# A change to a kernel

A Trainium2 kernel in Tile for eight cores. Each change is traced through the code before it is run; then its result is given, and at the end why.

## The inputs

From the reference program:

~~~python
kernel_name = 'mk_decoder_postln_d1_seqx_r4_7a6ce6'
~~~

The reference program's inputs, by name, type and shape, before any split over the cores:

~~~text
x: bfloat16 [4, 512, 256]
ctx_1024: bfloat16 [4, 512, 256]
L0_attn_Wq: bfloat16 [256, 256]
L0_attn_bq: bfloat16 [256]
L0_attn_Wk: bfloat16 [256, 256]
L0_attn_bk: bfloat16 [256]
L0_attn_Wv: bfloat16 [256, 256]
L0_attn_bv: bfloat16 [256]
L0_attn_Wo: bfloat16 [256, 256]
L0_attn_bo: bfloat16 [256]
L0_xattn_Wq: bfloat16 [256, 256]
L0_xattn_bq: bfloat16 [256]
L0_xattn_Wk: bfloat16 [256, 256]
L0_xattn_bk: bfloat16 [256]
L0_xattn_Wv: bfloat16 [256, 256]
L0_xattn_bv: bfloat16 [256]
L0_xattn_Wo: bfloat16 [256, 256]
L0_xattn_bo: bfloat16 [256]
L0_ffn_gate_w: bfloat16 [256, 8]
L0_ffn_gate_b: bfloat16 [8]
L0_ffn_w1: bfloat16 [8, 256, 1024]
L0_ffn_b1: bfloat16 [8, 1024]
L0_ffn_w2: bfloat16 [8, 1024, 256]
L0_ffn_b2: bfloat16 [8, 256]
L0_ffn_ws1: bfloat16 [256, 1024]
L0_ffn_bs1: bfloat16 [1024]
L0_ffn_ws2: bfloat16 [1024, 256]
L0_ffn_bs2: bfloat16 [256]
~~~

## The kernel

This version passes the check below.

~~~python
import ml_dtypes
import numpy as np
from contextlib import ExitStack
import concourse.bass as bass
from concourse import mybir
from concourse.libnrt import PhysicalAddress, get_dma_mask_from_physical, logical_to_physical_core_id
F32 = mybir.dt.float32
BF = mybir.dt.bfloat16
U32 = mybir.dt.uint32
AF = mybir.ActivationFunctionType
ALU = mybir.AluOpType
AX = mybir.AxisListType
PE = mybir.EngineType.PE
ACT = mybir.EngineType.Activation
SP = mybir.EngineType.SP
DVE = mybir.EngineType.DVE
POOL = mybir.EngineType.Pool
NEG = -1e30
def input_shard_spec():
    return {
        "x": (("core_a", "core_b"), None, None),
        "ctx_1024": (("core_a", "core_b"), None, None),
    }
def _const_ident():
    return np.eye(128, dtype=np.float32).astype(ml_dtypes.bfloat16)
def _const_bf():
    k = np.arange(128)[:, None]
    q = np.arange(128)[None, :]
    utri = (k <= q).astype(np.float32)
    ones = np.ones((128, 128), np.float32)
    iota = np.tile(np.arange(1, 129, dtype=np.float32)[None, :], (128, 1))
    iota8 = np.tile(np.arange(8, dtype=np.float32)[None, :], (128, 1))
    even = ((np.arange(128) // 16) % 2 == 0).astype(np.float32)[:, None]
    return np.concatenate([utri, ones, iota, iota8, even, 1.0 - even], axis=1).astype(ml_dtypes.bfloat16)
def _const_mask():
    m = np.zeros((2, 128, 4, 256), np.float32)
    p = np.arange(128)
    for h in range(2):
        for t in range(2):
            qpos = ((3 - t) if h else t) * 128 + p
            for kb in range(4):
                kpos = kb * 128 + p
                m[h, :, kb, t * 128:(t + 1) * 128] = np.where(kpos[:, None] > qpos[None, :], NEG, 0.0)
    return m.reshape(2, 128, 1024).astype(ml_dtypes.bfloat16)
def kernel(tc, ins, outs):
    nc = tc.nc
    out = outs[0]
    V, S, T, G, P = nc.vector, nc.scalar, nc.tensor, nc.gpsimd, nc.sync
    id_d = nc.inline_tensor(_const_ident(), name="cident")
    cb_d = nc.inline_tensor(_const_bf(), name="cbf")
    cm_d = nc.inline_tensor(_const_mask(), name="cmask")
    with ExitStack() as es:
        sb = es.enter_context(tc.sbuf_pool(name="sb", bufs=1))
        wk = es.enter_context(tc.sbuf_pool(name="wk", bufs=2))
        order = ExitStack()
        es.enter_context(order)
        order.enter_context(tc.manual_schedule(engines={PE, ACT, SP}))
        pools = ExitStack()
        cur = {}
        def phase(name, n_big, n_sm):
            pools.close()
            cur["p"] = pools.enter_context(tc.psum_pool(name=name, bufs=1, reuse_waits="tile"))
            cur["n"] = (n_big, n_sm)
        def sm(name, dt=F32):
            return cur["p"].tile([128, 512 if dt is F32 else 1024], dt, name=name, tag="sm", bufs=cur["n"][1])
        def big(name):
            return cur["p"].tile([128, 2, 512], F32, name=name, tag="big", bufs=cur["n"][0])
        phase("psA", 0, 8)
        x = ins["x"]
        ctx = ins["ctx_1024"]
        def wview(key):
            return ins[key].rearrange("(c p) n -> p c n", p=128)
        def wtile(nm):
            return sb.tile([128, 2, 256], BF, name=nm)
        zz = sb.tile([128, 512], BF, name="zz")
        V.memset(zz[:], 0.0)
        def warm(n, w=512, tile=None):
            pz = sm("pz") if tile is None else tile
            for _ in range(n):
                T.matmul(pz[:, 0:w], lhsT=zz[:, 0:128], rhs=zz[:, 0:w], start=True, stop=True, skip_group_check=True)
        warm(8)
        xs = sb.tile([128, 4, 256], BF, name="xs")
        P.dma_start(out=xs[:], in_=x[0, :, :].rearrange("(t p) n -> p t n", p=128))
        ident = sb.tile([128, 128], BF, name="ident")
        S.dma_start(out=ident[:], in_=id_d[:, :])
        wk1, wq1, wv1, wo1 = wtile("wk1"), wtile("wq1"), wtile("wv1"), wtile("wo1")
        S.dma_start(out=wq1[:], in_=wview("L0_attn_Wq"))
        S.dma_start(out=wk1[:], in_=wview("L0_attn_Wk"))
        S.preload_act_table_set("natural_log_exp_and_others")
        brow1 = sb.tile([6, 128], BF, name="brow1")
        def brow_load(i):
            key = ("L0_attn_bk", "L0_attn_bq", "L0_attn_bv")[i]
            P.dma_start(out=brow1[2 * i:2 * i + 2, :], in_=ins[key].rearrange("(a b) -> a b", b=128))
        brow_load(1)
        brow_load(0)
        h_t = T.partition_id() % 2
        h_g = G.partition_id() % 2
        mask = sb.tile([128, 4, 256], BF, name="mask")
        G.dma_start(out=mask[:], in_=cm_d[bass.ds(h_g, 1), :, :].rearrange("a p (k n) -> (a p) k n", k=4))
        P.dma_start(out=wv1[:], in_=wview("L0_attn_Wv"))
        brow_load(2)
        P.dma_start(out=wo1[:], in_=wview("L0_attn_Wo"))
        cs = sb.tile([128, 4, 256], BF, name="cs")
        P.dma_start(out=cs[:], in_=ctx[0, :, :].rearrange("(t p) n -> p t n", p=128))
        cb = sb.tile([128, 394], BF, name="cb")
        utri = cb[:, 0:128]
        ones = cb[:, 128:256]
        iota = cb[:, 256:384]
        iota8 = cb[:, 384:392]
        xw = sb.tile([128, 4, 2, 256], BF, name="xw")
        for i, key in enumerate(("L0_xattn_Wk", "L0_xattn_Wv", "L0_xattn_Wq", "L0_xattn_Wo")):
            P.dma_start(out=xw[:, i], in_=wview(key))
            if i == 1:
                P.dma_start(out=cb[:], in_=cb_d[:, :])
        brow2 = sb.tile([76, 128], BF, name="brow2")
        r = 0
        brofs = {}
        for key, n in (("L0_xattn_bk", 2), ("L0_xattn_bq", 2), ("L0_ffn_bs1", 8)):
            G.dma_start(out=brow2[r:r + n, :], in_=ins[key].rearrange("(a b) -> a b", b=128))
            brofs[key] = r
            r += n
        G.dma_start(out=brow2[r:r + 64, :], in_=ins["L0_ffn_b1"].rearrange("e (a b) -> (e a) b", b=128))
        brofs["L0_ffn_b1"] = r
        nb2 = r + 64
        xo = sb.tile([128, 2, 256], BF, name="xo")
        for t in range(2):
            G.dma_start(out=xo[:, t, :], in_=x[0, bass.ds(h_g * ((3 - 2 * t) * 128) + t * 128, 128), :])
        bo_b = sb.tile([128, 256], BF, name="bo_b")
        G.dma_start(out=bo_b[:], in_=ins["L0_attn_bo"].rearrange("(a n) -> a n", a=1).to_broadcast([128, 256]))
        orow = sb.tile([1, 3 * 256 + 8], BF, name="orow")
        for i, key in enumerate(("L0_xattn_bv", "L0_xattn_bo", "L0_ffn_bs2")):
            G.dma_start(out=orow[:, i * 256:(i + 1) * 256], in_=ins[key].rearrange("(a b) -> a b", a=1))
        G.dma_start(out=orow[:, 768:776], in_=ins["L0_ffn_gate_b"].rearrange("(a b) -> a b", a=1))
        gw = sb.tile([128, 2, 8], BF, name="gw")
        P.dma_start(out=gw[:], in_=wview("L0_ffn_gate_w"))
        b2 = sb.tile([8, 256], BF, name="b2")
        P.dma_start(out=b2[:], in_=ins["L0_ffn_b2"][:, :])
        ws1 = sb.tile([128, 2, 1024], BF, name="ws1")
        ws2 = sb.tile([128, 8, 256], BF, name="ws2")
        w1 = []
        w2 = []
        def moe_weight_loads(after):
            V.tensor_copy(out=ws1[0:1, 0, 0:1], in_=after)
            P.dma_start(out=ws1[:], in_=wview("L0_ffn_ws1"))
            P.dma_start(out=ws2[:], in_=ins["L0_ffn_ws2"].rearrange("(m p) n -> p m n", p=128))
            for e2 in range(4):
                a = sb.tile([128, 2, 2, 1024], BF, name=f"w1_{e2}")
                P.dma_start(out=a[:], in_=ins["L0_ffn_w1"][2 * e2:2 * e2 + 2].rearrange("e (c p) n -> p e c n", p=128))
                b = sb.tile([128, 2, 8, 256], BF, name=f"w2_{e2}")
                P.dma_start(out=b[:], in_=ins["L0_ffn_w2"][2 * e2:2 * e2 + 2].rearrange("e (m p) n -> p e m n", p=128))
                w1.extend([a[:, 0], a[:, 1]])
                w2.extend([b[:, 0], b[:, 1]])
        eps = sb.tile([128, 1], F32, name="eps")
        V.memset(eps[:], 1e-5)
        recv = sb.tile([128, 2, 2, 4, 256], BF, name="recv")
        V.memset(recv[:], 0.0)
        VE = sb.tile([128, 4, 257], BF, name="VE")
        V.memset(VE[:, :, 256:257], 1.0)
        V2 = sb.tile([128, 3, 16, 17], BF, name="V2")
        V.memset(V2[:, :, :, 16:17], 1.0)
        eo = sb.tile([128, 2], F32, name="eo")
        V.tensor_copy(out=eo[:], in_=cb[:, 392:394])
        xob = sb.tile([128, 2, 256], F32, name="xob")
        G.tensor_tensor(out=xob[:], in0=xo[:], in1=bo_b[:].unsqueeze(1).to_broadcast([128, 2, 256]), op=ALU.add)
        xT = sb.tile([128, 2, 512], BF, name="xT")
        for c in range(2):
            pt = sm("pt_x", BF)
            for t in range(4):
                T.transpose(pt[:, t * 128:(t + 1) * 128], xs[:, t, c * 128:(c + 1) * 128], ident[:])
            (S.copy if c else V.tensor_copy)(out=xT[:, c, :], in_=pt[:, 0:512])
        bcol1 = sb.tile([128, 6], F32, name="bcol1")
        pt = sm("pt_b1", BF)
        T.transpose(pt[:, 0:6], brow1[:, :], ident[0:6, 0:6])
        V.tensor_copy(out=bcol1[:], in_=pt[:, 0:6])
        KT = sb.tile([128, 2, 512], BF, name="KT")
        QT = sb.tile([128, 2, 256], BF, name="QT")
        VT = sb.tile([128, 2, 512], BF, name="VT")
        def proj512(w, dst, b0):
            for m in range(2):
                pk = sm("pk")
                for c in range(2):
                    T.matmul(pk[:], lhsT=w[:, c, m * 128:(m + 1) * 128], rhs=xT[:, c, :], start=c == 0, stop=c == 1)
                if m == 0:
                    V.tensor_scalar(out=dst[:, 0, :], in0=pk[:], scalar1=bcol1[:, b0:b0 + 1], scalar2=None, op0=ALU.add)
                else:
                    S.activation(out=dst[:, 1, :], in_=pk[:], func=AF.Identity, bias=bcol1[:, b0 + 1:b0 + 2])
        def blk(t):
            return h_t * ((3 - 2 * t) * 128) + t * 128
        for m in range(2):
            pq = sm("pq")
            for t in range(2):
                for c in range(2):
                    T.matmul(pq[:, t * 128:(t + 1) * 128], lhsT=wq1[:, c, m * 128:(m + 1) * 128],
                             rhs=xT[:, c, bass.ds(blk(t), 128)], start=c == 0, stop=c == 1)
            if m == 0:
                V.tensor_scalar(out=QT[:, 0, :], in0=pq[:, 0:256], scalar1=bcol1[:, 2:3], scalar2=None, op0=ALU.add)
            else:
                S.activation(out=QT[:, 1, :], in_=pq[:, 0:256], func=AF.Identity, bias=bcol1[:, 3:4])
        proj512(wk1, KT, 0)
        proj512(wv1, VT, 4)
        PT = sb.tile([128, 4, 256], BF, name="PT")
        for kb in range(4):
            if kb % 2 == 0:
                sc = sm("sc")
            o = sc[:, (kb % 2) * 256:(kb % 2) * 256 + 256]
            for m in range(2):
                T.matmul(o, lhsT=KT[:, m, kb * 128:(kb + 1) * 128], rhs=QT[:, m, :], start=m == 0, stop=False)
            T.matmul(o, lhsT=ident[:], rhs=mask[:, kb, :], start=False, stop=True)
            if kb % 2:
                S.activation(out=PT[:, kb - 1:kb + 1, :].rearrange("p k n -> p (k n)"), in_=sc[:], func=AF.Exp,
                             scale=1.0 / 16)
        cT = sb.tile([128, 2, 384], BF, name="cT")
        xwT = sb.tile([128, 4, 2, 256], BF, name="xwT")
        K2 = [sb.tile([128, 2, 384], BF, name=f"K2_{par}") for par in range(2)]
        bcol = sb.tile([128, nb2], F32, name="bcol")
        def bc(key, i):
            o = brofs[key] + i
            return bcol[:, o:o + 1]
        def xw_transpose(i, eng, later=False):
            pt = sm("pt_w", BF)
            for ec in range(2):
                for fc in range(2):
                    o = ec * 256 + fc * 128
                    T.transpose(pt[:, o:o + 128], xw[:, i, fc, ec * 128:(ec + 1) * 128], ident[:])
            def evac():
                (V.tensor_copy if eng is V else S.copy)(out=xwT[:, i].rearrange("p c n -> p (c n)"), in_=pt[:, 0:512])
            if later:
                return evac
            evac()
        for t in range(4):
            if t % 2 == 0:
                pv = sm("pv2")
            o = pv[:, (t % 2) * 256:(t % 2) * 256 + 256]
            for m in range(2):
                T.matmul(o, lhsT=VT[:, m, t * 128:(t + 1) * 128], rhs=wo1[:, m, :], start=m == 0, stop=m == 1)
            if t % 2:
                (S.copy if t == 3 else V.tensor_copy)(out=VE[:, t - 1:t + 1, 0:256],
                                                      in_=pv[:].rearrange("p (t n) -> p t n", t=2))
        for c in range(2):
            pt = sm("pt_c", BF)
            for t in range(3):
                T.transpose(pt[:, t * 128:(t + 1) * 128],
                            cs[:].rearrange("p t n -> p (t n)")[:, bass.ds(2 * blk(t) + c * 128, 128)], ident[:])
            V.tensor_copy(out=cT[:, c, :], in_=pt[:, 0:384])
        def ln_moments(xin, pfx):
            st = wk.tile([128, 6], F32, name="st", tag=f"st{pfx}")
            V.bn_stats(out=st[:], in_=xin)
            mv = wk.tile([128, 2], F32, name="mv", tag=f"mv{pfx}")
            V.bn_aggr(out=mv[:], in_=st[:])
            return mv
        def ln_rstd(mv, pfx):
            ln = wk.tile([128, 1], F32, name="ln", tag=f"ln{pfx}")
            S.activation(out=ln[:], in_=mv[:, 1:2], func=AF.Ln, bias=eps[:])
            rs = wk.tile([128, 1], F32, name="rs", tag=f"rs{pfx}")
            S.activation(out=rs[:], in_=ln[:], func=AF.Exp, scale=-0.5)
            return rs
        def ln_stats(xin, pfx):
            mv = ln_moments(xin, pfx)
            return mv, ln_rstd(mv, pfx)
        def ln_apply(eng, o, xin, mv, rs):
            eng.tensor_scalar(out=o, in0=xin, scalar1=mv[:, 0:1], scalar2=rs[:], op0=ALU.subtract, op1=ALU.mult)
        x1f = sb.tile([128, 2, 256], F32, name="x1f")
        x1l = sb.tile([128, 2, 256], BF, name="x1l")
        x1b = sb.tile([128, 2, 256], BF, name="x1b")
        rsum = sb.tile([128, 66], F32, name="rsum")
        def self_pv(probs):
            po = sm("po")
            for k in range(4):
                T.matmul(po[:, 0:257], lhsT=probs(k), rhs=VE[:, k, :], start=k == 0, stop=k == 3)
            return po
        def self_norm(q, po, ri, eng):
            xp, mv = self_moments([po], [ri], [q])[0]
            self_apply(q, xp, mv, ln_rstd(mv, "a"), eng)
        def self_moments(po, ri, qs):
            n = range(len(po))
            xp = [wk.tile([128, 256], F32, name="xp") for i in n]
            st = [wk.tile([128, 6], F32, name="st", tag="sta") for i in n]
            mv = [wk.tile([128, 2], F32, name="mv", tag="mva") for i in n]
            for i in n:
                V.reciprocal(out=ri[i], in_=po[i][:, 256:257])
            for i, q in zip(n, qs):
                V.scalar_tensor_tensor(out=xp[i][:], in0=po[i][:, 0:256], scalar=ri[i], in1=xob[:, q, :], op0=ALU.mult,
                                       op1=ALU.add)
            for i in n:
                V.bn_stats(out=st[i][:], in_=xp[i][:])
            for i in n:
                V.bn_aggr(out=mv[i][:], in_=st[i][:])
            return list(zip(xp, mv))
        def self_apply(q, xp, mv, rs, eng):
            ln_apply(V, x1b[:, q, :], xp[:], mv, rs)
            ln_apply(eng, x1f[:, q, :], xp[:], mv, rs)
            eng.tensor_tensor(out=x1l[:, q, :], in0=x1f[:, q, :], in1=x1b[:, q, :], op=ALU.subtract)
        def k2_proj(m):
            pk = sm("pk2")
            for c in range(2):
                T.matmul(pk[:, 0:384], lhsT=xwT[:, 0, c, m * 128:(m + 1) * 128], rhs=cT[:, c, :], start=c == 0, stop=c == 1)
            return pk
        def k2_evac(m, pk):
            for par in range(2):
                S.activation(out=K2[par][:, m, :], in_=pk[:, 0:384], func=AF.Identity, scale=eo[:, par:par + 1],
                             bias=bkeo[:, 2 * par + m:2 * par + m + 1])
        order.close()
        order.enter_context(tc.manual_schedule(engines={PE, ACT, SP, DVE}))
        xw_transpose(0, V)
        xw_transpose(1, S)
        pt = sm("pt_b", BF)
        T.transpose(pt[:, 0:nb2], brow2[:, :], ident[0:nb2, 0:nb2])
        V.tensor_copy(out=bcol[:], in_=pt[:, 0:nb2])
        assert brofs["L0_xattn_bk"] == 0
        pos = [self_pv(lambda k, q=q: PT[:, k, q * 128:(q + 1) * 128]) for q in range(2)]
        moe_weight_loads(bcol[0:1, 0:1])
        xw_transpose(2, S)
        pk2 = [k2_proj(0), k2_proj(1)]
        xw3_evac = xw_transpose(3, V, later=True)
        xm = self_moments(pos, [rsum[:, 64 + q:65 + q] for q in range(2)], range(2))
        bkeo = sb.tile([128, 4], F32, name="bkeo")
        for par in range(2):
            V.tensor_scalar(out=bkeo[:, 2 * par:2 * par + 2], in0=bcol[:, 0:2], scalar1=eo[:, par:par + 1], scalar2=None,
                            op0=ALU.mult)
        rs1 = [ln_rstd(mv, "a") for _, mv in xm]
        for q in range(2):
            self_apply(q, *xm[q], rs1[q], G)
        for m in range(2):
            k2_evac(m, pk2[m])
        pv3 = [sm("pv3"), sm("pv3")]
        def v2_proj(t):
            o = pv3[t // 2][:, (t % 2) * 256:(t % 2) * 256 + 256]
            for c in range(2):
                T.matmul(o, lhsT=cT[:, c, t * 128:(t + 1) * 128], rhs=xwT[:, 1, c, :], start=c == 0, stop=False)
            T.matmul(o, lhsT=ones[0:1, :], rhs=orow[:, 0:256], start=False, stop=True)
        v2_proj(0)
        v2_proj(1)
        v2_proj(2)
        S.copy(out=V2[:, 0:2, :, 0:16], in_=pv3[0][:].rearrange("p (t h d) -> p t h d", d=16, t=2))
        def transpose256(src, name, pool=sb, fill=None):
            dst = pool.tile([128, 2, 256], BF, name=name)
            for t in range(2):
                pt = sm("pt_" + name, BF)
                for c in range(2):
                    T.transpose(pt[:, c * 128:(c + 1) * 128], src[:, t, c * 128:(c + 1) * 128], ident[:])
                V.tensor_copy(out=dst[:, :, t * 128:(t + 1) * 128], in_=pt[:, 0:256].rearrange("p (c n) -> p c n", c=2))
                if fill is not None:
                    warm(1, 256, fill)
            return dst
        Q2 = sb.tile([128, 2, 256], BF, name="Q2")
        def project_q2(x1T):
            for m in range(2):
                pq = sm("pq2")
                for c in range(2):
                    T.matmul(pq[:, 0:256], lhsT=xwT[:, 2, c, m * 128:(m + 1) * 128], rhs=x1T[:, c, :], start=c == 0, stop=c == 1)
                V.tensor_scalar(out=Q2[:, m, :], in0=pq[:, 0:256], scalar1=bc("L0_xattn_bq", m), scalar2=None, op0=ALU.add)
        x1T = transpose256(x1b, "x1T")
        project_q2(x1T)
        V.tensor_copy(out=V2[:, 2, :, 0:16], in_=pv3[1][:, 0:256].rearrange("p (h d) -> p h d", d=16))
        xw3_evac()
        order.close()
        order.enter_context(tc.manual_schedule(engines={PE, ACT, SP}))
        phase("psB", 2, 2)
        units = []
        for c in range(2):
            for par in range(2):
                units += [("own", c, par, gp) for gp in range(2)] + [("nbr", c, 0, par)]
        pps = {}
        AC = {}
        def scores(u):
            kind, c, par, gp = units[u]
            s2 = big("sc2")
            if kind == "own":
                for gi in range(2):
                    g = gp * 2 + gi
                    rows = slice(32 * g, 32 * g + 32)
                    for kb in range(2):
                        T.matmul(s2[:, gi, kb * 256:(kb + 1) * 256], lhsT=K2[par][rows, c, kb * 128:(kb + 1) * 128],
                                 rhs=Q2[rows, c, :], start=True, stop=True, tile_position=(32 * g, 0))
                pp = wk.tile([128, 2, 2, 256], BF, name="pp", tag="pp", bufs=4)
                S.activation(out=pp[:].rearrange("p a b n -> p a (b n)"), in_=s2[:], func=AF.Exp, scale=0.25)
            else:
                for gi in range(2):
                    g = gp * 2 + gi
                    rows = slice(32 * g, 32 * g + 32)
                    for pa in range(2):
                        T.matmul(s2[:, gi, pa * 128:(pa + 1) * 128], lhsT=K2[pa][rows, c, 256:384],
                                 rhs=Q2[rows, c, 128:256], start=True, stop=True, tile_position=(32 * g, 0))
                pp = wk.tile([128, 2, 2, 128], BF, name="pn", tag="pn", bufs=3)
                S.activation(out=pp[:].rearrange("p a b n -> p a (b n)"), in_=s2[:, :, 0:256], func=AF.Exp, scale=0.25)
            pps[u] = pp
        def pv_unit(u):
            kind, c, par, gp = units[u]
            pp = pps[u]
            if (c, 0) not in AC:
                for q in range(2):
                    AC[c, q] = [sm("AC")[:, 0:272].rearrange("p (a h d) -> p a h d", a=2, h=8), True]
            def mm(q, a, hh, lhsT, kb, last):
                t = AC[c, q]
                T.matmul(t[0][:, a, hh, :], lhsT=lhsT, rhs=V2[:, kb, c * 8 + hh, :], start=t[1], stop=last, skip_group_check=True)
                t[1] = False
            if kind == "own":
                for q in range(2):
                    for gi in range(2):
                        hh = (gp * 2 + gi) * 2 + par
                        for kb in range(2):
                            w = pp[:, gi, kb, q * 128:(q + 1) * 128]
                            if kb == q:
                                mm(q, 0, hh, w, kb, True)
                            mm(q, 1, hh, w, kb, kb == 1 and q == 0)
            else:
                for gi in range(2):
                    for pa in range(2):
                        mm(1, 1, (gp * 2 + gi) * 2 + pa, pp[:, gi, pa, :], 2, True)
        tO = sb.tile([128, 2, 2, 2, 128], BF, name="tO")
        def combine(c, q):
            t = AC[c, q][0]
            i = 16 * (2 * c + q)
            rr = rsum[:, i:i + 16].rearrange("p (a h) -> p a h", a=2)
            V.reciprocal(out=rr, in_=t[:, :, :, 16])
            V.tensor_tensor(out=tO[:, q, c].rearrange("p a (h d) -> p a h d", d=16), in0=t[:, :, :, 0:16],
                            in1=rr.unsqueeze(3).to_broadcast([128, 2, 8, 16]), op=ALU.mult)
        OT = sb.tile([128, 2, 2, 128], BF, name="OT")
        po2 = [cur["p"].tile([128, 512], F32, name="po2", tag=f"po2_{q}", bufs=1) for q in range(2)]
        def out_transpose(c, q, eng):
            o = po2[q][:, 256 + c * 128:256 + (c + 1) * 128]
            for a in range(2):
                T.matmul(o, lhsT=tO[:, q, c, a, :], rhs=ident[:], start=False, stop=a == 1, skip_group_check=True)
            (S.copy if eng is S else V.tensor_copy)(out=OT[:, q, c, :], in_=o)
        def out_mm(q, lhsT, rhs, start=False, stop=False):
            T.matmul(po2[q][:, 0:256], lhsT=lhsT, rhs=rhs, start=start, stop=stop, skip_group_check=True)
        def out_proj(c, q):
            out_mm(q, OT[:, q, c, :], xwT[:, 3, c, :], stop=c == 1)
        extra = {}
        for q in range(2):
            extra[2 + 3 * q] = lambda q=q: out_mm(q, ident[:], x1b[:, q, :], start=True)
            extra[3 + 3 * q] = lambda q=q: out_mm(q, ident[:], x1l[:, q, :])
            extra[4 + 3 * q] = lambda q=q: out_mm(q, ones[0:1, :], orow[:, 256:512])
        extra[8] = lambda: [out_transpose(0, q, V) for q in range(2)]
        extra[9] = lambda: out_proj(0, 0)
        extra[10] = lambda: out_proj(0, 1)
        for u in range(2):
            scores(u)
        for u in range(len(units)):
            kind, c, par, gp = units[u]
            if u + 2 < len(units):
                scores(u + 2)
            pv_unit(u)
            if kind == "own" and (par, gp) == (1, 1):
                combine(c, 0)
            if kind == "nbr" and gp == 1:
                combine(c, 1)
            if u in extra:
                extra[u]()
        x2f = sb.tile([128, 2, 256], F32, name="x2f")
        x2l = sb.tile([128, 2, 256], BF, name="x2l")
        x2b = sb.tile([128, 2, 256], BF, name="x2b")
        order.close()
        order.enter_context(tc.manual_schedule(engines={PE, ACT, SP, DVE}))
        for q in range(2):
            out_transpose(1, q, S)
        for q in range(2):
            out_proj(1, q)
        pz2 = big("pz2")[:, 0, :]
        warm(3, 512, pz2)
        sts = [ln_moments(po2[q][:, 0:256], "b") for q in range(2)]
        sts = [(mv, ln_rstd(mv, "b")) for mv in sts]
        for q in range(2):
            ln_apply(V, x2b[:, q, :], po2[q][:, 0:256], *sts[q])
        nmr = sb.tile([128, 2], F32, name="nmr")
        for q in range(2):
            G.tensor_scalar(out=nmr[:, q:q + 1], in0=sts[q][0][:, 0:1], scalar1=sts[q][1][:], scalar2=-1.0, op0=ALU.mult,
                            op1=ALU.mult)
            S.activation(out=x2f[:, q, :], in_=po2[q][:, 0:256], func=AF.Identity, scale=sts[q][1][:], bias=nmr[:, q:q + 1])
        S.preload_act_table_set("gelu_and_others")
        def gate(x2T_, pool, eng):
            pg = sm("pg")
            for t in range(2):
                o = pg[:, t * 8:(t + 1) * 8]
                for c in range(2):
                    T.matmul(o, lhsT=x2T_[:, c, t * 128:(t + 1) * 128], rhs=gw[:, c, :], start=c == 0, stop=False)
                T.matmul(o, lhsT=ones[0:1, :], rhs=orow[:, 768:776], start=False, stop=True)
            lg = pool.tile([128, 2, 8], F32, name="lg")
            V.tensor_copy(out=lg[:].rearrange("p t e -> p (t e)"), in_=pg[:, 0:16])
            mx = pool.tile([128, 2, 8], F32, name="mx")
            ix = pool.tile([128, 2, 8], U32, name="ix")
            for t in range(2):
                V.max(out=mx[:, t, :], in_=lg[:, t, :])
                V.max_index(out=ix[:, t, :], in_max=mx[:, t, :], in_values=lg[:, t, :])
            ixf = pool.tile([128, 2, 2], F32, name="ixf")
            V.tensor_copy(out=ixf[:], in_=ix[:, :, 0:2])
            oh = pool.tile([128, 2, 2, 8], F32, name="oh")
            for t in range(2):
                V.tensor_tensor(out=oh[:, t], in0=iota8.unsqueeze(1).to_broadcast([128, 2, 8]),
                                in1=ixf[:, t, :].unsqueeze(2).to_broadcast([128, 2, 8]), op=ALU.is_equal)
            Mb = pool.tile([128, 2, 8], BF, name="Mb")
            V.tensor_tensor(out=Mb[:], in0=oh[:, :, 0, :], in1=oh[:, :, 1, :], op=ALU.add)
            df = pool.tile([128, 2], F32, name="df")
            eng.tensor_tensor(out=df[:], in0=mx[:, :, 0], in1=mx[:, :, 1], op=ALU.subtract)
            th = pool.tile([128, 2], F32, name="th")
            S.activation(out=th[:], in_=df[:], func=AF.Tanh, scale=0.5)
            wt = pool.tile([128, 2, 2], F32, name="wt")
            eng.tensor_scalar(out=wt[:, :, 0], in0=th[:], scalar1=0.5, scalar2=0.5, op0=ALU.mult, op1=ALU.add)
            eng.tensor_scalar(out=wt[:, :, 1], in0=th[:], scalar1=-0.5, scalar2=0.5, op0=ALU.mult, op1=ALU.add)
            ohw = pool.tile([128, 2, 2, 8], F32, name="ohw")
            for t in range(2):
                eng.tensor_tensor(out=ohw[:, t], in0=oh[:, t], in1=wt[:, t, :].unsqueeze(2).to_broadcast([128, 2, 8]), op=ALU.mult)
            Cf = pool.tile([128, 2, 8], F32, name="Cf")
            eng.tensor_tensor(out=Cf[:], in0=ohw[:, :, 0, :], in1=ohw[:, :, 1, :], op=ALU.add)
            Cb = pool.tile([128, 2, 8], BF, name="Cb")
            eng.tensor_copy(out=Cb[:], in_=Cf[:])
            return Mb, Cf, Cb
        x2T = transpose256(x2b, "x2T", fill=pz2)
        Mb, Cf, Cb = gate(x2T, sb, G)
        phase("psC", 0, 6)
        for q in range(2):
            G.tensor_tensor(out=x2l[:, q, :], in0=x2f[:, q, :], in1=x2b[:, q, :], op=ALU.subtract)
        order.close()
        order.enter_context(tc.manual_schedule(engines={PE, ACT, SP}))
        yac = cur["p"].tile([128, 512], F32, name="yac")
        ptb = cur["p"].tile([128, 512], F32, name="ptb")
        yacc = [yac[:, t * 256:(t + 1) * 256] for t in range(2)]
        hs = sb.tile([128, 8, 256], BF, name="hs")
        def shared1(half):
            for bk in range(2):
                ph = sm("phs")
                for mi in range(2):
                    m = 4 * half + 2 * bk + mi
                    for c in range(2):
                        T.matmul(ph[:, mi * 256:(mi + 1) * 256], lhsT=ws1[:, c, m * 128:(m + 1) * 128], rhs=x2T[:, c, :],
                                 start=c == 0, stop=c == 1)
                for mi in range(2):
                    m = 4 * half + 2 * bk + mi
                    S.activation(out=hs[:, m, :], in_=ph[:, mi * 256:(mi + 1) * 256], func=AF.Gelu,
                                 bias=bc("L0_ffn_bs1", m))
        shared1(0)
        shared1(1)
        pp_ = sm("ppos")
        T.matmul(pp_[:, 0:16], lhsT=utri, rhs=Mb[:].rearrange("p t e -> p (t e)"), start=True, stop=False)
        T.matmul(pp_[:, 8:16], lhsT=ones, rhs=Mb[:, 0, :], start=False, stop=True)
        rcl = sb.tile([128, 66], F32, name="rcl")
        G.tensor_scalar(out=rcl[:], in0=rsum[:], scalar1=1e-30, scalar2=1e20, op0=ALU.max, op1=ALU.min)
        rbad = sb.tile([128, 66], BF, name="rbad")
        V.tensor_tensor(out=rbad[:], in0=rcl[:], in1=rsum[:], op=ALU.not_equal)
        T.matmul(pp_[0:1, 32:98], lhsT=ones[:, 0:1], rhs=rbad[:], start=True, stop=True)
        for t in range(2):
            T.matmul(pp_[0:1, 128:136], lhsT=ones[:, 0:1], rhs=Mb[:, t, :], start=t == 0, stop=t == 1)
        vpos = sb.tile([128, 16], F32, name="vpos")
        V.tensor_tensor(out=vpos[:], in0=pp_[:, 0:16], in1=Mb[:].rearrange("p t e -> p (t e)"), op=ALU.mult)
        Pe = sb.tile([128, 8, 2, 128], BF, name="Pe")
        PeW = sb.tile([128, 8, 2, 128], BF, name="PeW")
        for e in range(8):
            for t in range(2):
                V.tensor_scalar(out=Pe[:, e, t, :], in0=iota, scalar1=vpos[:, t * 8 + e:t * 8 + e + 1], scalar2=None,
                                op0=ALU.is_equal)
                G.tensor_scalar(out=PeW[:, e, t, :], in0=iota, scalar1=vpos[:, t * 8 + e:t * 8 + e + 1],
                                scalar2=Cf[:, t, e:e + 1], op0=ALU.is_equal, op1=ALU.mult)
        flf = sb.tile([1, 16], F32, name="flf")
        V.memset(flf[:], 0.0)
        V.tensor_reduce(out=flf[:, 1:2], in_=pp_[0:1, 32:98], op=ALU.add, axis=AX.X)
        V.tensor_copy(out=flf[:, 2:10], in_=pp_[0:1, 128:136])
        V.tensor_reduce(out=flf[:, 0:1], in_=pp_[0:1, 128:136], op=ALU.max, axis=AX.X)
        V.tensor_scalar(out=flf[:, 0:1], in0=flf[:, 0:1], scalar1=128.0, scalar2=0.0, op0=ALU.subtract, op1=ALU.max)
        V.tensor_tensor(out=flf[:, 0:1], in0=flf[:, 0:1], in1=flf[:, 1:2], op=ALU.add)
        fl = sb.tile([1, 16], mybir.dt.int32, name="fl")
        V.tensor_copy(out=fl[:], in_=flf[:])
        for t in range(2):
            for m in range(8):
                T.matmul(yacc[t], lhsT=hs[:, m, t * 128:(t + 1) * 128], rhs=ws2[:, m, :], start=(m == 0 and t == 0), stop=False,
                         skip_group_check=True)
            T.matmul(yacc[t], lhsT=ones[0:1, :], rhs=orow[:, 512:768], start=False, stop=False, skip_group_check=True)
            for xr in (x2b, x2l):
                T.matmul(yacc[t], lhsT=ident[:], rhs=xr[:, t, :], start=False, stop=False, skip_group_check=True)
        CT = sb.tile([8, 2, 128], BF, name="CT")
        XT, hT, PTe, Y = {}, {}, {}, {}
        hot = {(e, t): Pe[:, e, t, :] for e in range(8) for t in range(2)}
        hotw = {(e, t): PeW[:, e, t, :] for e in range(8) for t in range(2)}
        def dispatch(e, Pe=hot):
            pgx = sm("pgx")
            for c in range(2):
                for t in range(2):
                    T.matmul(pgx[:, c * 128:(c + 1) * 128], lhsT=x2b[:, t, c * 128:(c + 1) * 128], rhs=Pe[e, t],
                             start=t == 0, stop=t == 1)
            XT[e] = wk.tile([128, 2, 128], BF, name="XT", tag="XT", bufs=2)
            V.tensor_copy(out=XT[e][:].rearrange("p c n -> p (c n)"), in_=pgx[:, 0:256])
        def slots_t(e, PeW=hotw):
            o = ptb[:, (e % 2) * 256:(e % 2) * 256 + 256]
            for t in range(2):
                T.matmul(o[:, t * 128:(t + 1) * 128], lhsT=PeW[e, t], rhs=ident[:], start=True, stop=True)
            PTe[e] = wk.tile([128, 256], BF, name="PTe", tag="PTe", bufs=3)
            V.tensor_copy(out=PTe[e][:], in_=o)
        def first(e):
            hT[e] = wk.tile([128, 8, 128], BF, name="hT", tag="hT", bufs=2)
            for bk in range(2):
                phe = sm("phe")
                for mi in range(4):
                    m = 4 * bk + mi
                    for c in range(2):
                        T.matmul(phe[:, mi * 128:(mi + 1) * 128], lhsT=w1[e][:, c, m * 128:(m + 1) * 128], rhs=XT[e][:, c, :],
                                 start=c == 0, stop=c == 1)
                for mi in range(4):
                    m = 4 * bk + mi
                    S.activation(out=hT[e][:, m, :], in_=phe[:, mi * 128:(mi + 1) * 128], func=AF.Gelu,
                                 bias=bc("L0_ffn_b1", e * 8 + m))
        def second(e):
            py = sm("py")
            for m in range(8):
                T.matmul(py[:, 0:256], lhsT=hT[e][:, m, :], rhs=w2[e][:, m, :], start=m == 0, stop=m == 7)
            Y[e] = wk.tile([128, 256], BF, name="Y", tag="Y", bufs=2)
            V.tensor_copy(out=Y[e][:], in_=py[:, 0:256])
        def scatter(e):
            for t in range(2):
                T.matmul(yacc[t], lhsT=PTe[e][:, t * 128:(t + 1) * 128], rhs=Y[e][:], start=False, stop=e == 7,
                         skip_group_check=True)
        dispatch(0)
        for e in range(8):
            first(e)
            if e == 0:
                for t in range(2):
                    pc = sm("pcT", BF)
                    T.transpose(pc[0:8, 0:128], Cb[:, t, :], ident[:])
                    V.tensor_copy(out=CT[:, t, :], in_=pc[0:8, 0:128])
            if e + 1 < 8:
                dispatch(e + 1)
            slots_t(e)
            if e == 0:
                for t in range(2):
                    T.matmul(yacc[t], lhsT=CT[:, t, :], rhs=b2[:], start=False, stop=False, skip_group_check=True)
            if e >= 2:
                scatter(e - 2)
            if e >= 1:
                second(e - 1)
            if e == 3:
                flag = nc.values_load(fl[0:1, 0:1], engines=(PE, ACT, DVE))
        S.preload_act_table_set("natural_log_exp_and_others")
        second(7)
        scatter(6)
        scatter(7)
        def more_slots(e):
            vp2 = slow.tile([128, 2], F32, name="vp2")
            for t in range(2):
                V.tensor_scalar(out=vp2[:, t:t + 1], in0=vpos[:, t * 8 + e:t * 8 + e + 1], scalar1=128.0, scalar2=None,
                                op0=ALU.subtract)
            pe2 = slow.tile([128, 1, 2, 128], BF, name="pe2")
            pw2 = slow.tile([128, 1, 2, 128], BF, name="pw2")
            for t in range(2):
                V.tensor_scalar(out=pe2[:, 0, t, :], in0=iota, scalar1=vp2[:, t:t + 1], scalar2=None, op0=ALU.is_equal)
                V.tensor_scalar(out=pw2[:, 0, t, :], in0=iota, scalar1=vp2[:, t:t + 1], scalar2=Cf[:, t, e:e + 1],
                                op0=ALU.is_equal, op1=ALU.mult)
            dispatch(e, {(e, t): pe2[:, 0, t, :] for t in range(2)})
            slots_t(e, {(e, t): pw2[:, 0, t, :] for t in range(2)})
            first(e)
            second(e)
            scatter(e)
        def safe_path():
            for q in range(2):
                s = sm("s_self")
                for m in range(2):
                    T.matmul(s[:], lhsT=QT[:, m, q * 128:(q + 1) * 128], rhs=KT[:, m, :], start=m == 0, stop=False)
                for kb in range(4):
                    T.matmul(s[:, kb * 128:(kb + 1) * 128], lhsT=mask[:, kb, q * 128:(q + 1) * 128], rhs=ident[:],
                             start=False, stop=kb == 3)
                mxs = slow.tile([128, 1], F32, name="mxs")
                V.tensor_reduce(out=mxs[:], in_=s[:], op=ALU.max, axis=AX.X)
                nms = slow.tile([128, 1], F32, name="nms")
                V.tensor_scalar(out=nms[:], in0=mxs[:], scalar1=-1.0 / 16, scalar2=None, op0=ALU.mult)
                p = slow.tile([128, 512], BF, name="p_self")
                S.activation(out=p[:], in_=s[:], func=AF.Exp, bias=nms[:], scale=1.0 / 16)
                pt = sm("pt_self", BF)
                for kb in range(4):
                    T.transpose(pt[:, kb * 128:(kb + 1) * 128], p[:, kb * 128:(kb + 1) * 128], ident[:])
                pT = slow.tile([128, 4, 128], BF, name="pT_self")
                V.tensor_copy(out=pT[:].rearrange("p k n -> p (k n)"), in_=pt[:, 0:512])
                ri = slow.tile([128, 1], F32, name="ri_self")
                self_norm(q, self_pv(lambda k: pT[:, k, :]), ri[:], V)
            project_q2(transpose256(x1b, "x1T_s", slow))
            Os = slow.tile([128, 2, 256], BF, name="Os")
            for q in range(2):
                nk = 2 + q
                for hd in range(16):
                    c, hh = divmod(hd, 8)
                    g, par = divmod(hh, 2)
                    rows = slice(32 * g, 32 * g + 32)
                    s = sm("s_x")
                    T.matmul(s[:, 0:nk * 128], lhsT=Q2[rows, c, q * 128:(q + 1) * 128], rhs=K2[par][rows, c, 0:nk * 128],
                             start=True, stop=True, tile_position=(32 * g, 0))
                    views = [s[:, q * 128:(q + 1) * 128], s[:, 0:nk * 128]]
                    mx2 = slow.tile([128, 2], F32, name="mx2")
                    nm2 = slow.tile([128, 2], F32, name="nm2")
                    l2 = slow.tile([128, 2], F32, name="l2")
                    pr = [slow.tile([128, 128], F32, name="p_own"), slow.tile([128, 384], F32, name="p_win")]
                    prv = [pr[0][:], pr[1][:, 0:nk * 128]]
                    for a in range(2):
                        V.tensor_reduce(out=mx2[:, a:a + 1], in_=views[a], op=ALU.max, axis=AX.X)
                    V.tensor_scalar(out=nm2[:], in0=mx2[:], scalar1=-0.25, scalar2=None, op0=ALU.mult)
                    for a in range(2):
                        S.activation(out=prv[a], in_=views[a], func=AF.Exp, bias=nm2[:, a:a + 1], scale=0.25)
                        V.tensor_reduce(out=l2[:, a:a + 1], in_=prv[a], op=ALU.add, axis=AX.X)
                    V.reciprocal(out=l2[:], in_=l2[:])
                    V.tensor_scalar(out=prv[1], in0=prv[1], scalar1=l2[:, 1:2], scalar2=None, op0=ALU.mult)
                    own = pr[1][:, q * 128:(q + 1) * 128]
                    V.scalar_tensor_tensor(out=own, in0=prv[0], scalar=l2[:, 0:1], in1=own, op0=ALU.mult, op1=ALU.add)
                    w = slow.tile([128, 384], BF, name="w_x")
                    V.tensor_copy(out=w[:, 0:nk * 128], in_=prv[1])
                    pt = sm("pt_x2", BF)
                    for kb in range(nk):
                        T.transpose(pt[:, kb * 128:(kb + 1) * 128], w[:, kb * 128:(kb + 1) * 128], ident[:])
                    wT = slow.tile([128, 384], BF, name="wT_x")
                    V.tensor_copy(out=wT[:, 0:nk * 128], in_=pt[:, 0:nk * 128])
                    po = sm("po_x")
                    for kb in range(nk):
                        T.matmul(po[:, 0:16], lhsT=wT[:, kb * 128:(kb + 1) * 128], rhs=V2[:, kb, hd, 0:16], start=kb == 0,
                                 stop=kb == nk - 1)
                    V.tensor_copy(out=Os[:, q, hd * 16:(hd + 1) * 16], in_=po[:, 0:16])
            OsT = transpose256(Os, "OsT", slow)
            acc = slow.tile([128, 2, 256], F32, name="acc")
            for q in range(2):
                po = sm("po_s")[:, 0:256]
                for c in range(2):
                    T.matmul(po, lhsT=OsT[:, c, q * 128:(q + 1) * 128], rhs=xwT[:, 3, c, :], start=c == 0, stop=False)
                for xr in (x1b, x1l):
                    T.matmul(po, lhsT=ident[:], rhs=xr[:, q, :], start=False, stop=False)
                T.matmul(po, lhsT=ones[0:1, :], rhs=orow[:, 256:512], start=False, stop=True)
                mv, rs = ln_stats(po, "b")
                ln_apply(V, x2b[:, q, :], po, mv, rs)
                ln_apply(V, acc[:, q, :], po, mv, rs)
            xT2 = transpose256(x2b, "x2T_s", slow)
            _, Cs, Csb = gate(xT2, slow, V)
            hsl = slow.tile([128, 8, 256], BF, name="hsl")
            CTs = slow.tile([8, 2, 128], BF, name="CTs")
            for t in range(2):
                pc = sm("pcT_s", BF)
                T.transpose(pc[0:8, 0:128], Csb[:, t, :], ident[:])
                V.tensor_copy(out=CTs[:, t, :], in_=pc[0:8, 0:128])
            for e in range(9):
                wa, wb, bias = (ws1, ws2, ("L0_ffn_bs1", 0)) if e == 8 else (w1[e], w2[e], ("L0_ffn_b1", 8 * e))
                for m in range(8):
                    ph = sm("ph_s")
                    for c in range(2):
                        T.matmul(ph[:, 0:256], lhsT=wa[:, c, m * 128:(m + 1) * 128], rhs=xT2[:, c, :], start=c == 0,
                                 stop=c == 1)
                    S.activation(out=hsl[:, m, :], in_=ph[:, 0:256], func=AF.Gelu, bias=bc(bias[0], bias[1] + m))
                for t in range(2):
                    py = sm("py_s")[:, 0:256]
                    for m in range(8):
                        T.matmul(py, lhsT=hsl[:, m, t * 128:(t + 1) * 128], rhs=wb[:, m, :], start=m == 0,
                                 stop=m == 7 and e < 8)
                    if e == 8:
                        T.matmul(py, lhsT=ones[0:1, :], rhs=orow[:, 512:768], start=False, stop=False)
                        T.matmul(py, lhsT=CTs[:, t, :], rhs=b2[:], start=False, stop=True)
                        V.tensor_tensor(out=acc[:, t, :], in0=py, in1=acc[:, t, :], op=ALU.add)
                    else:
                        V.scalar_tensor_tensor(out=acc[:, t, :], in0=py, scalar=Cs[:, t, e:e + 1], in1=acc[:, t, :],
                                               op0=ALU.mult, op1=ALU.add)
            for t in range(2):
                V.tensor_copy(out=yacc[t], in_=acc[:, t, :])
        mine = [sb.tile([128, 256], BF, name=f"mine{t}") for t in range(2)]
        def final_norm():
            st = [wk.tile([128, 6], F32, name="st", tag="stc") for t in range(2)]
            mv = [wk.tile([128, 2], F32, name="mv", tag="mvc") for t in range(2)]
            ln = [wk.tile([128, 1], F32, name="ln", tag="lnc") for t in range(2)]
            rs = [wk.tile([128, 1], F32, name="rs", tag="rsc") for t in range(2)]
            for t in range(2):
                V.bn_stats(out=st[t][:], in_=yacc[t])
            for t in range(2):
                V.bn_aggr(out=mv[t][:], in_=st[t][:])
            for t in range(2):
                S.activation(out=ln[t][:], in_=mv[t][:, 1:2], func=AF.Ln, bias=eps[:])
                S.activation(out=rs[t][:], in_=ln[t][:], func=AF.Exp, scale=-0.5)
                ln_apply(V, mine[t][:], yacc[t], mv[t], rs[t])
        order.close()
        order.enter_context(tc.manual_schedule(engines={PE, ACT, SP, DVE}))
        slow = es.enter_context(tc.sbuf_pool(name="slow", bufs=1))
        with tc.If(flag > 0, preferred_fallthrough_block=False) as rare:
            unsafe = nc.values_load(fl[0:1, 1:2], engines=(PE, ACT, DVE))
            with tc.If(unsafe > 0) as br:
                safe_path()
            with br.Else():
                for e in range(8):
                    count = nc.values_load(fl[0:1, 2 + e:3 + e], engines=(PE, ACT, DVE))
                    with tc.If(count > 128):
                        more_slots(e)
            S.preload_act_table_set("natural_log_exp_and_others")
            final_norm()
        with rare.Else():
            final_norm()
        order.close()
        with tc.collective(replica_groups=[list(range(8))], shared_outs=[recv[:]], sems=2) as cc:
            for arm in tc.SwitchCoreId([POOL]):
                rank = arm.logical % 8
                def phys(r):
                    return logical_to_physical_core_id(arm.logical - rank + r, arm.node_id_4, trn_type="TRN2")
                to = phys(0)
                pa = PhysicalAddress.from_phys(to, node_id=arm.node_id_4)
                for t in range(2):
                    cc.remote_dma(recv[:, t, rank % 2, rank // 2, :], mine[t][:], remote_sem=cc.sems[t], pid=pa.pnc,
                                  routing_id=pa.rid, dma_engine_mask=get_dma_mask_from_physical(arm.pa.phys, to))
                if rank == 0:
                    total = sum(get_dma_mask_from_physical(phys(r), to).bit_count() for r in range(8))
                    for t in range(2):
                        cc.wait_inc(cc.sems[t], total, acquire=[recv[:, t]])
        ov = out.rearrange("b (k p) n -> k p b n", p=128)
        for t in range(2):
            for h in range(2):
                k = t if h == 0 else 3 - t
                P.dma_start(out=ov[k], in_=recv[:, t, h])
        pools.close()
~~~

## The check

Each version is built for the chip and then run in the instruction-level simulator with its race detector on. The run must end, and the outputs must be finite and agree with the reference within bounds. A version can fail by a data race, a semaphore race, a deadlock, NaN or inf, wrong values, a read of memory that it has not written, or a refusal by the build. The simulator fills memory that was never written with NaN and refuses most reads of bytes that still belong to an earlier tile. Tile gives a tile its slot at its first write; tiles of one tag take their slots in the order in which the code first writes them, while other ready work may be reordered; a deadlock over slots is found when the kernel is built.

## Change 1, to the kernel above

~~~diff
--- before.py
+++ after.py
@@ -276,9 +276,8 @@
             xp = [wk.tile([128, 256], F32, name="xp") for i in n]
             st = [wk.tile([128, 6], F32, name="st", tag="sta") for i in n]
             mv = [wk.tile([128, 2], F32, name="mv", tag="mva") for i in n]
-            for i in n:
+            for i, q in zip(n, qs):
                 V.reciprocal(out=ri[i], in_=po[i][:, 256:257])
-            for i, q in zip(n, qs):
                 V.scalar_tensor_tensor(out=xp[i][:], in0=po[i][:, 0:256], scalar=ri[i], in1=xob[:, q, :], op0=ALU.mult,
                                        op1=ALU.add)
             for i in n:
@@ -342,13 +341,13 @@
                 if fill is not None:
                     warm(1, 256, fill)
             return dst
-        Q2 = sb.tile([128, 2, 256], BF, name="Q2")
+        Q2 = [sb.tile([128, 256], BF, name=f"Q2_{m}") for m in range(2)]
         def project_q2(x1T):
             for m in range(2):
                 pq = sm("pq2")
                 for c in range(2):
                     T.matmul(pq[:, 0:256], lhsT=xwT[:, 2, c, m * 128:(m + 1) * 128], rhs=x1T[:, c, :], start=c == 0, stop=c == 1)
-                V.tensor_scalar(out=Q2[:, m, :], in0=pq[:, 0:256], scalar1=bc("L0_xattn_bq", m), scalar2=None, op0=ALU.add)
+                V.tensor_scalar(out=Q2[m][:], in0=pq[:, 0:256], scalar1=bc("L0_xattn_bq", m), scalar2=None, op0=ALU.add)
         x1T = transpose256(x1b, "x1T")
         project_q2(x1T)
         V.tensor_copy(out=V2[:, 2, :, 0:16], in_=pv3[1][:, 0:256].rearrange("p (h d) -> p h d", d=16))
@@ -358,8 +357,7 @@
         phase("psB", 2, 2)
         units = []
         for c in range(2):
-            for par in range(2):
-                units += [("own", c, par, gp) for gp in range(2)] + [("nbr", c, 0, par)]
+            units += [("own", c, par, gp) for par in range(2) for gp in range(2)] + [("nbr", c, 0, 0)]
         pps = {}
         AC = {}
         def scores(u):
@@ -371,18 +369,19 @@
                     rows = slice(32 * g, 32 * g + 32)
                     for kb in range(2):
                         T.matmul(s2[:, gi, kb * 256:(kb + 1) * 256], lhsT=K2[par][rows, c, kb * 128:(kb + 1) * 128],
-                                 rhs=Q2[rows, c, :], start=True, stop=True, tile_position=(32 * g, 0))
+                                 rhs=Q2[c][rows, :], start=True, stop=True, tile_position=(32 * g, 0))
                 pp = wk.tile([128, 2, 2, 256], BF, name="pp", tag="pp", bufs=4)
                 S.activation(out=pp[:].rearrange("p a b n -> p a (b n)"), in_=s2[:], func=AF.Exp, scale=0.25)
             else:
-                for gi in range(2):
-                    g = gp * 2 + gi
+                for g in range(4):
                     rows = slice(32 * g, 32 * g + 32)
                     for pa in range(2):
-                        T.matmul(s2[:, gi, pa * 128:(pa + 1) * 128], lhsT=K2[pa][rows, c, 256:384],
-                                 rhs=Q2[rows, c, 128:256], start=True, stop=True, tile_position=(32 * g, 0))
-                pp = wk.tile([128, 2, 2, 128], BF, name="pn", tag="pn", bufs=3)
-                S.activation(out=pp[:].rearrange("p a b n -> p a (b n)"), in_=s2[:, :, 0:256], func=AF.Exp, scale=0.25)
+                        o = (g % 2) * 256 + pa * 128
+                        T.matmul(s2[:, g // 2, o:o + 128], lhsT=K2[pa][rows, c, 256:384],
+                                 rhs=Q2[c][rows, 128:256], start=True, stop=True, tile_position=(32 * g, 0))
+                pp = wk.tile([128, 4, 2, 128], BF, name="pn", tag="pn", bufs=2)
+                S.activation(out=pp[:].rearrange("p g a n -> p (g a n)"), in_=s2[:].rearrange("p a n -> p (a n)"),
+                             func=AF.Exp, scale=0.25)
             pps[u] = pp
         def pv_unit(u):
             kind, c, par, gp = units[u]
@@ -404,9 +403,9 @@
                                 mm(q, 0, hh, w, kb, True)
                             mm(q, 1, hh, w, kb, kb == 1 and q == 0)
             else:
-                for gi in range(2):
+                for g in range(4):
                     for pa in range(2):
-                        mm(1, 1, (gp * 2 + gi) * 2 + pa, pp[:, gi, pa, :], 2, True)
+                        mm(1, 1, g * 2 + pa, pp[:, g, pa, :], 2, True)
         tO = sb.tile([128, 2, 2, 2, 128], BF, name="tO")
         def combine(c, q):
             t = AC[c, q][0]
@@ -426,14 +425,15 @@
             T.matmul(po2[q][:, 0:256], lhsT=lhsT, rhs=rhs, start=start, stop=stop, skip_group_check=True)
         def out_proj(c, q):
             out_mm(q, OT[:, q, c, :], xwT[:, 3, c, :], stop=c == 1)
+        for q in range(2):
+            out_mm(q, ident[:], x1b[:, q, :], start=True)
+            out_mm(q, ones[0:1, :], orow[:, 256:512])
         extra = {}
         for q in range(2):
-            extra[2 + 3 * q] = lambda q=q: out_mm(q, ident[:], x1b[:, q, :], start=True)
-            extra[3 + 3 * q] = lambda q=q: out_mm(q, ident[:], x1l[:, q, :])
-            extra[4 + 3 * q] = lambda q=q: out_mm(q, ones[0:1, :], orow[:, 256:512])
-        extra[8] = lambda: [out_transpose(0, q, V) for q in range(2)]
-        extra[9] = lambda: out_proj(0, 0)
-        extra[10] = lambda: out_proj(0, 1)
+            extra[2 + q] = lambda q=q: out_mm(q, ident[:], x1l[:, q, :])
+        extra[6] = lambda: out_transpose(0, 0, V)
+        extra[7] = lambda: [out_transpose(0, 1, V), out_proj(0, 0)]
+        extra[8] = lambda: out_proj(0, 1)
         for u in range(2):
             scores(u)
         for u in range(len(units)):
@@ -441,21 +441,23 @@
             if u + 2 < len(units):
                 scores(u + 2)
             pv_unit(u)
-            if kind == "own" and (par, gp) == (1, 1):
-                combine(c, 0)
-            if kind == "nbr" and gp == 1:
-                combine(c, 1)
+            if u == 8:
+                order.close()
+                order.enter_context(tc.manual_schedule(engines={PE, ACT, SP, DVE}))
             if u in extra:
                 extra[u]()
+            if u in (3, 8):
+                combine(c, 0)
+            if u in (4, 9):
+                combine(c, 1)
+            if u == 8:
+                out_transpose(1, 0, V)
         x2f = sb.tile([128, 2, 256], F32, name="x2f")
         x2l = sb.tile([128, 2, 256], BF, name="x2l")
         x2b = sb.tile([128, 2, 256], BF, name="x2b")
-        order.close()
-        order.enter_context(tc.manual_schedule(engines={PE, ACT, SP, DVE}))
-        for q in range(2):
-            out_transpose(1, q, S)
-        for q in range(2):
-            out_proj(1, q)
+        out_proj(1, 0)
+        out_transpose(1, 1, S)
+        out_proj(1, 1)
         pz2 = big("pz2")[:, 0, :]
         warm(3, 512, pz2)
         sts = [ln_moments(po2[q][:, 0:256], "b") for q in range(2)]
@@ -677,7 +679,7 @@
                     g, par = divmod(hh, 2)
                     rows = slice(32 * g, 32 * g + 32)
                     s = sm("s_x")
-                    T.matmul(s[:, 0:nk * 128], lhsT=Q2[rows, c, q * 128:(q + 1) * 128], rhs=K2[par][rows, c, 0:nk * 128],
+                    T.matmul(s[:, 0:nk * 128], lhsT=Q2[c][rows, q * 128:(q + 1) * 128], rhs=K2[par][rows, c, 0:nk * 128],
                              start=True, stop=True, tile_position=(32 * g, 0))
                     views = [s[:, q * 128:(q + 1) * 128], s[:, 0:nk * 128]]
                     mx2 = slow.tile([128, 2], F32, name="mx2")
~~~

### Trace

1. Hunks in order.
 - self_moments: reciprocal and scalar_tensor_tensor now share one loop (`ri`, `po`, `xp`, `xob`).
 - `Q2` becomes two tiles `Q2_0`, `Q2_1` of [128,256], written in project_q2.
 - units: per c, four "own" then one "nbr", 10 units instead of 12.
 - scores: own reads `Q2[c][rows, :]`; nbr handles four g in one `sc2` tile (two PSUM banks), with a new `pn` shape [128,4,2,128], bufs 2, and one full-width Exp.
 - pv_unit: nbr loops over g 0..3.
 - po2 start and bias matmuls move before the loop; `extra` is renumbered.
 - Main loop: the manual schedule switches at u == 8, combines run at u 3, 4, 8, 9, and an early out_transpose(1,0,V) is added.
 - Tail: out_proj(1,0), out_transpose(1,1,S), out_proj(1,1).
 - safe_path reads `Q2[c]`.

2. self_moments. Does any read precede its write? For i=0, `V.reciprocal(out=ri[i], ...)` precedes the scalar_tensor_tensor that takes `scalar=ri[i]`; i=1 is the same. In DVE order the reciprocal of po[1] now follows xp[0]. Tile places the semaphore for the read after write. po comes from PE matmuls already issued. In safe_path, self_norm calls it with one element, so `zip(n, qs)` gives (0, q). Values are unchanged.

3. Q2. Is every reader renamed? The printed readers are scores own (`Q2[c][rows, :]`), scores nbr (`Q2[c][rows, 128:256]`) and safe_path (`Q2[c][rows, q * 128:(q + 1) * 128]`). The writer is `V.tensor_scalar(out=Q2[m][:], ...)`, m = 0 and 1, all 256 columns. The old `Q2[:, m, :]` had m as the feature half, which is c in the readers. K2[par] rows at 32g and Q2 rows at 32g still agree with `tile_position=(32 * g, 0)`. The names close.

4. Units by hand. u=0..3: own c0, (par,gp) = (0,0),(0,1),(1,0),(1,1). u=4: nbr c0. u=5..8: own c1. u=9: nbr c1. scores(0), scores(1) run first, then scores(u+2) precedes pv_unit(u). The `big` tag has two slots: scores(2) reuses unit 0's slot after that unit's Exp, and that Exp depends only on earlier PE work. `pn` is made twice, at scores(4) and scores(9), with two slots. `pp` has four slots: scores(5) makes the fifth pp tile at u=3, after pv_unit(0) was issued. No cycle appears.

5. psB banks: big 2×2 = 4, sm 2, po2_0 and po2_1 one each: 8 of 8, as before. The two po2 banks are now written before any `sc2`. Can PE wait for ever on a psA reader? Those readers (pv3[1] copy, xw3_evac, Q2 evacuations) precede this point and depend on earlier PE work, so the wait ends.

6. AC slots. AC(0,0), AC(0,1) take both sm slots at u=0. AC(1,0), AC(1,1) are first written at pv_unit(5). Have both old tiles been read by then? `if u in (3, 8): combine(c, 0)` reads AC(0,0) at u=3 and `if u in (4, 9): combine(c, 1)` reads AC(0,1) at u=4. Both precede u=5. AC(0,1) is complete at u=4: own units fill a=0 and a=1, and the nbr adds eight heads `g * 2 + pa` = 0..7 with V2 block 2. The first matmul per AC tile has start=True; the remaining heads find clear bits and overwrite first. Sums agree.

7. po2 accumulation. Does an early start break the transposes in columns 256:512? `out_mm(q, ident[:], x1b[:, q, :], start=True)` is now first in each bank and clears the whole bank's bits once. out_transpose uses start=False: a=0 overwrites on clear bits, a=1 adds, on separate columns for c=0 and c=1. No later start occurs in those banks before the moments are taken. The terms in 0:256 are x1b, bias, x1l (u=2,3), out_proj c=0 and c=1: all five remain. x1l is written by self_apply, long before.

8. Extra order. out_transpose(0,0) at u=6 needs tO c0 q0 from u=3. At u=7 out_transpose(0,1) needs u=4, and out_proj(0,0) reads the OT copy from u=6. At u=8 out_proj(0,1) reads the OT copy from u=7. In the tail at u=8, combine(1,0) precedes out_transpose(1,0,V). At u=9 combine(1,1) precedes out_transpose(1,1,S).

9. DVE order after the switch at u=8: reciprocal and multiply of AC(1,0), OT copy, then combine(1,1). The OT copy waits for PE's two transposing matmuls, which wait on the multiply ahead of it in DVE order. PE's pv_unit(9) follows, needing the Exp of scores(9), issued at u=7. The chain is acyclic.

10. nbr scores in detail. Which row tile writes which bank? `o = (g % 2) * 256 + pa * 128` and `T.matmul(s2[:, g // 2, o:o + 128], ...)`. With s2 [128,2,512] F32, index g//2 is a 2 KiB bank.
 - g=0: bank 0, columns 0:128, 128:256, position (0,0).
 - g=1: bank 0, columns 256:384, 384:512, position (32,0).
 - g=2: bank 1, columns 0:256, position (64,0).
 - g=3: bank 1, columns 256:512, position (96,0).
 
 The columns tile both banks with no gap, so the 1024-wide Exp reads only written data, and the `p (g a n)` flattening matches `p (a n)`. Each matmul is its own start/stop group, so the bit clears lose no data.

11. Are two row tiles in one bank ordered? The removed form wrote `s2[:, gi, ...]` with g = gp*2+gi, so each row tile had a bank to itself within the unit. The new form issues g=0 pa=1 at (0,0) and directly afterwards g=1 pa=0 at (32,0), both into bank 0 on all four partition quadrants. The Trainium skill's TensorE page says that matmuls on distinct row groups run concurrently, with starts about 4 ns apart. Each streams 128 columns, so they overlap.

12. Does in-order completion on PE close it? No: completing in order does not keep two streams from writing one bank in the same cycle. The Trainium skill's PSUM page says that different row tiles must not access one bank at the same time, that software must synchronise them, and that such writes raise a collision, measured at four or more fp32 columns. Here there are 128. Tile gives two TensorE instructions on one tile queue order only, which does not cover different row tiles. No semaphore or other instruction stands between g=0 and g=1, or between g=2 and g=3. Disjoint columns do not help, since the conflict is per bank and quadrant. This is met at scores(4), issued at u=2, and again at scores(9).

13. Remaining places. The own branch keeps gi as bank, one row tile per bank. The K=1 bias matmul into po2 uses array rows that the K=128 matmul before it also occupies, so it is not a disjoint row tile. pn grows from 3×1024 to 2×2048 bytes per partition, 1 KiB more, which is small. safe_path scores use one row tile per `s_x` tile.

14. Weighing. Indices, accumulation, slots and DVE order close. The one open fault is the merged nbr tile: row tiles 0 and 1 share bank 0, and 2 and 3 share bank 1, issued back to back with nothing ordering them. It occurs on every schedule, since PE follows code order. The forecast is a data race of the PSUM bank conflict kind, first in scores(4). The doubt is whether the detector models concurrent row tiles; were it not to, the values would agree and the version would pass.

Verdict before the run: it fails with a data race (chance of passing: 33 in 100).

### Result

The version failed with a data race.

~~~text
concourse.bass_interp.WorkerRaceCondition: Worker process crashed during simulation: 1 (exit code 1), 2 (exit code 1), 3 (exit code 1), 4 (exit code 1), 5 (exit code 1), 6 (exit code 1), 7 (exit code 1), 8 (exit code 1)
Worker 1 raised bass_rust.PsumBankConflict: PSUM bank conflict (core 0): PE WRITE(sc2_478) and the earlier PE WRITE(sc2_478) both use PSUM bank 2, partitions 0-31, and nothing orders them: the earlier instruction is PE instruction #302 and engine PE is only synchronized with PE instructions through #242. PSUM collision: two Tensor Engine matmuls from different row tiles (stationary operands at SBUF partitions 0 and 32, tiling mode 32x128) write the same PSUM bank quadrant (partitions 0-127 and 0-127) without ordering. The PE array runs different row tiles of one tiling mode concurrently; on tr [cut]
Prior Instruction I-480 :  PE Matmult out=[dt.float32@sc2_478_set+128:[[1024, 128], [1, 128]]] in=[dt.bfloat16@Q2_0_388_set+128:[[256, 32], [1, 128]], dt.bfloat16@K2_1_249_set+256:[[768, 32], [1, 128]]] start_tensor_calc=True stop_tensor_calc=True tile_size=(32, 128) tile_position=(0, 0) ldweights=False  layer=timed_kernel
Current Instruction I-481 :  PE Matmult out=[dt.float32@sc2_478_set+256:[[1024, 128], [1, 128]]] in=[dt.bfloat16@Q2_0_388_set+8320:[[256, 32], [1, 128]], dt.bfloat16@K2_0_248_set+24832:[[768, 32], [1, 128]]] start_tensor_calc=True stop_tensor_calc=True tile_size=(32, 128) tile_position=(32, 0) ldweights=False  layer=timed_kernel
Prior Instruction Traceback:
File "kernel.py", line 442, in kernel
scores(u + 2)
File "kernel.py", line 380, in scores
T.matmul(s2[:, g // 2, o:o + 128], lhsT=K2[pa][rows, c, 256:384],
~~~

## Trying a fix

Steps 11 and 12 found this fault. I-480 is the g=0, pa=1 matmul at position (0, 0), I-481 the g=1, pa=0 matmul at (32, 0); both write bank 2 of sc2_478 through `s2[:, g // 2, o:o + 128]`. PE is synchronized only through #242, the earlier write being #302.

~~~diff
--- before.py
+++ after.py
@@ -363,6 +363,6 @@
         def scores(u):
             kind, c, par, gp = units[u]
-            s2 = big("sc2")
             if kind == "own":
+                s2 = big("sc2")
                 for gi in range(2):
                     g = gp * 2 + gi
@@ -374,13 +374,15 @@
                 S.activation(out=pp[:].rearrange("p a b n -> p a (b n)"), in_=s2[:], func=AF.Exp, scale=0.25)
             else:
-                for g in range(4):
-                    rows = slice(32 * g, 32 * g + 32)
-                    for pa in range(2):
-                        o = (g % 2) * 256 + pa * 128
-                        T.matmul(s2[:, g // 2, o:o + 128], lhsT=K2[pa][rows, c, 256:384],
-                                 rhs=Q2[c][rows, 128:256], start=True, stop=True, tile_position=(32 * g, 0))
                 pp = wk.tile([128, 4, 2, 128], BF, name="pn", tag="pn", bufs=2)
-                S.activation(out=pp[:].rearrange("p g a n -> p (g a n)"), in_=s2[:].rearrange("p a n -> p (a n)"),
-                             func=AF.Exp, scale=0.25)
+                for half in range(2):
+                    s2 = big("sc2")
+                    for gi in range(2):
+                        g = half * 2 + gi
+                        rows = slice(32 * g, 32 * g + 32)
+                        for pa in range(2):
+                            T.matmul(s2[:, gi, pa * 128:(pa + 1) * 128], lhsT=K2[pa][rows, c, 256:384],
+                                     rhs=Q2[c][rows, 128:256], start=True, stop=True, tile_position=(32 * g, 0))
+                    S.activation(out=pp[:, 2 * half:2 * half + 2].rearrange("p g a n -> p g (a n)"), in_=s2[:, :, 0:256],
+                                 func=AF.Exp, scale=0.25)
             pps[u] = pp
         def pv_unit(u):
~~~

Each neighbour unit now takes two `sc2` tiles, so every row tile has its own bank within a tile. A reused slot waits for the Exp of its previous tile, which itself waited for that tile's matmuls. PSUM stays at 8 banks. At scores(4) the two tiles wait for the Exps of units 2 and 3, both issued earlier, so no cycle appears. The ten units and two `pn` tiles remain. The risk left is a later fault hidden by this one. Chance of passing: 88 in 100.

The patched version passed the check.

The pass confirms the bank map: each neighbour half fills its own `sc2` tile, one row tile per bank, so the patch cures the fault and adds no explicit wait. It gives up the single tile and full-width Exp: `sc2` tiles rise from 10 to 12, and scores(4) and scores(9) each take both slots. The ten units stay. No hunk was tested alone, and the patched version was not run on a chip.

## Why change 1 failed

The deciding rule stands in the Trainium skill's PSUM page and in the message: different row tiles of one tiling mode run concurrently and may not write one bank quadrant unordered. Tile adds nothing to queue order here. The original kernel's `s2[:, gi, ...]` with `g = gp * 2 + gi` gave each row tile its own bank within a unit.

The hazard is real on a chip: for two such writes the PSUM page measured error 1004 at four or more fp32 columns per matmul, and here each writes 128. This kernel on a chip: not run.

The trace in hindsight. The forecast was right. Steps 10 to 12 decided it: the bank map by g, then queue order set against concurrent row tiles. The traceback through `scores(u + 2)` fits scores(4) issued at u=2. The result settles the doubt in step 14: the detector does model concurrent row tiles. The first run stopped at this pair. The patched version kept the split `Q2`, the combine order, the early po2 start and the schedule switch at u == 8, and passed, which agrees with the closings of steps 3 and 6 to 9. Its slot use differs from the one that step 4 counted: each neighbour unit takes two `sc2` tiles, and the build found no deadlock over them.

To carry over. When matmuls with different `tile_position` rows are merged into one PSUM tile, map each row tile to the banks and quadrants that it writes. Two row tiles of one tiling mode that write one bank quadrant can collide, even on disjoint columns and in queue order, unless a wait or an explicit drain orders them. Giving each its own bank needs no such wait.
